# A change to a kernel

A Trainium2 kernel in raw Bass. Each change is traced through the code before it is run; then its result is given, and at the end why.

## The inputs

From the reference program:

~~~python
kernel_name = 'mk_hybrid_d2_jaxref_r8_9a4760'
~~~

The reference program's inputs, by name, type and shape:

~~~text
L0_attn_a_x: float32 [2, 512, 512]
L0_attn_a_Wq_d: float32 [512, 12]
L0_attn_a_bq_d: float32 [12]
L0_attn_a_W_qk: float32 [12, 128]
L0_attn_a_b_qk: float32 [128]
L0_attn_a_Wkv_d: float32 [512, 4]
L0_attn_a_bkv_d: float32 [4]
L0_attn_a_Wv_u: float32 [4, 512]
L0_attn_a_bv_u: float32 [512]
L0_attn_a_Wo: float32 [512, 512]
L0_attn_a_bo: float32 [512]
L0_attn_b_Wq: float32 [4096, 512]
L0_attn_b_Wkr: float32 [512, 512]
L0_attn_b_Wdk: float32 [512, 512]
L0_attn_b_Wupk: float32 [512, 512]
L0_attn_b_Wupv: float32 [1024, 512]
L0_attn_b_Wo: float32 [512, 4096]
L0_ffn_weight: float32 [512, 512]
L0_ffn_bias: float32 [512]
L0_ffn_lora_A: float32 [3, 16, 512]
L0_ffn_lora_B: float32 [3, 512, 16]
L0_ffn_lora_start_indices: int32 [4]
L1_attn_a_wq_a: float32 [192, 512]
L1_attn_a_q_norm_w: float32 [192]
L1_attn_a_wq_b: float32 [6144, 192]
L1_attn_a_wkv_a: float32 [128, 512]
L1_attn_a_kv_norm_w: float32 [64]
L1_attn_a_wkv_b: float32 [8192, 64]
L1_attn_a_wo: float32 [512, 4096]
L1_attn_b_qkv_w: float32 [512, 1536]
L1_attn_b_qkv_b: float32 [1536]
L1_attn_b_out_w: float32 [512, 512]
L1_attn_b_out_b: float32 [512]
L1_ffn_W_base: float32 [512, 512]
L1_ffn_b_base: float32 [512]
L1_ffn_W_router: float32 [8, 512]
L1_ffn_A: float32 [8, 16, 512]
L1_ffn_B: float32 [8, 512, 16]
~~~

## The kernel

This version passes the check below. Parts that the changes do not touch are left out, as marked.

~~~python
from contextlib import ExitStack
import numpy as np
import concourse.bass as bass
from concourse import mybir
F32 = mybir.dt.float32
F32R = mybir.dt.float32r
BF16 = mybir.dt.bfloat16
I32 = mybir.dt.int32
U16 = mybir.dt.uint16
U32 = mybir.dt.uint32
ALU = mybir.AluOpType
ACT = mybir.ActivationFunctionType
AX = mybir.AxisListType
P = 128
BATCH, SEQ, DIM = 2, 512, 512
TILES = BATCH * SEQ // P
QT = SEQ // P
KT = DIM // P
HEADS = 32
# ... lines 20 to 497 left out
def ffn1_chain(nc, m, d, prefix, project=False):
# ... lines 499 to 501 left out
    HALF = TILES // 2
# ... lines 503 to 505 left out
    with ExitStack() as ctx:
# ... lines 507 to 544 left out
        half = lambda x, q: x[:, HALF * q:HALF * (q + 1)]
# ... lines 546 to 568 left out
        def _(act):
# ... lines 570 to 586 left out
            def odds(q):
                act.wait_ge(s_gap, q + 1)
                act.activation(half(ratio, q), half(gap, q), ACT.Exp).then_inc(s_ratio, 1)
            def weighted_hi(q):
                act.wait_ge(s_turned, q + 1)
                act.activation(half(weightedT_hi, q), turned[:, :, :], ACT.Copy).then_inc(s_thi, 1)
# ... lines 593 to 653 left out
        def _(dve):
# ... lines 655 to 683 left out
            def choose(q):
                tiles = range(HALF * q, HALF * (q + 1))
                logit = half(routed, q)[:, :, ER:NA]
                numbers = expert_no[:, :].unsqueeze(1).broadcast_to([P, HALF, EXPERTS])
                by_expert = lambda x: half(x, q).broadcast_to([P, HALF, EXPERTS])
# ... lines 689 to 695 left out
                note(dve.tensor_copy(half(at1f, q), half(at1, q)[:, :, 0:1]))
                settle()
                note(dve.tensor_tensor(half(hot1, q), numbers, by_expert(at1f), ALU.is_equal))
                settle()
                note(dve.scalar_tensor_tensor(half(rest, q), half(hot1, q), -3.0e38, logit, ALU.mult, ALU.add))
# ... lines 701 to 704 left out
                dve.tensor_tensor(half(gap, q), half(top2, q)[:, :, 0:1], half(top1, q)[:, :, 0:1],
# ... lines 706 to 709 left out
                note(dve.tensor_copy(half(at2f, q), half(at2, q)[:, :, 0:1]))
                settle()
                note(dve.tensor_tensor(half(hot2, q), numbers, by_expert(at2f), ALU.is_equal))
            def share(q):
                tiles = range(HALF * q, HALF * (q + 1))
                by_expert = lambda x: half(x, q).broadcast_to([P, HALF, EXPERTS])
                dve.wait_ge(s_ratio, q + 1)
                note(dve.tensor_scalar(half(denom, q), half(ratio, q), 1.0, None, ALU.add))
                settle()
                note(dve.reciprocal(half(share1, q), half(denom, q)))
                settle()
                note(dve.tensor_tensor(half(share2, q), half(share1, q), half(ratio, q), ALU.mult))
                note(dve.tensor_tensor(half(hot1, q), half(hot1, q), by_expert(share1), ALU.mult))
                settle()
                note(dve.tensor_tensor(half(hot2, q), half(hot2, q), by_expert(share2), ALU.mult))
                settle()
                note(dve.tensor_tensor(half(combine, q), half(hot1, q), half(hot2, q), ALU.add))
# ... lines 727 to 732 left out
            def weighted_lo(q):
                dve.wait_ge(s_thi, q + 1)
                dve.tensor_tensor(half(weightedT_lo, q), turned[:, :, :], half(weightedT_hi, q).bitcast(F32),
# ... lines 736 to 818 left out
        def _(pe):
# ... lines 820 to 856 left out
            def base(t):
                if t >= 3:
                    pe.wait_ge(s_x, t - 2)
                for k in range(KT):
                    if t == 0:
                        pe.wait_ge(s_wlo, k + 1)
                    mm3(pe, y[t % 3][:, :], pair(xT_hi, xT_lo, slice(None), t, k), pair(w_hi, w_lo, slice(None), k),
# ... lines 864 to 872 left out
            def experts(t):
# ... lines 874 to 879 left out
                mm3(pe, y[t % 3][:, :], pair(weightedT_hi, weightedT_lo, slice(None), t), (wb_hi[:, :], wb_lo[:, :]),
# ... lines 881 to 927 left out
class Units:
    def __init__(self, n, per_turn, fills, together, vdim, causal=True, sum_in_v=False,
                 probs=None, o_sb=None, probsT_odd=None, score_banks=2):
# ... lines 931 to 938 left out
        if sum_in_v:
            self.recip = n.sb("recip", [P, BATCH, QT, together])
            self.o_sb = n.sb("o_sb", [P, BATCH, QT, P]) if o_sb is None else o_sb
# ... lines 942 to 944 left out
        if together == 1:
            self.probsT = n.sb("probsT", [P, 4, QT, P])
        else:
            shape = [P, QT, together, QT, P]
            self.probsT = [n.sb("probsT", shape), n.sb("probsT_odd", shape) if probsT_odd is None else probsT_odd]
# ... lines 950 to 953 left out
        self.s_pv, self.s_fill, self.s_hi, self.s_lo = [n.sem(k) for k in ("pv", "fill", "outhi", "outlo")]
    def pe_start(self, pe):
        for s in (self.s_scores, self.s_turned, self.s_pv, self.s_fill):
# ... lines 957 to 987 left out
    def times_v(self, pe, i, u, qt, fill, v_of):
        pe.wait_ge(self.s_copied[u % 2], done(i * (self.per_turn // 2) + u // 2))
        if qt == 0:
            pe.wait_ge(self.s_lo, done(i * self.fills + fill - len(self.out)))
        for k in range(self.keys(qt)):
            last = pe.matmul(self.out[fill % len(self.out)][:, qt, :], v_of(k), self.probsT[:, u % 4, k, :], start=k == 0,
                             stop=k == self.keys(qt) - 1)
        last.then_inc(self.s_fill if qt == QT - 1 else self.s_pv, 1)
# ... lines 996 to 998 left out
    def times_v_together(self, pe, i, h, fill, v_of):
        self.wait_probs(pe, i, h)
        pe.wait_ge(self.s_lo, done(i * self.fills + fill - len(self.out)))
        for k in range(QT):
            first = k if self.causal else 0
            for e in range(self.together):
                last = pe.matmul(self.out[fill % len(self.out)][e * self.vdim:(e + 1) * self.vdim, first:QT, :].rearrange(
                    "v t q -> v (t q)"), v_of(e, k), self.probsT[h % 2][:, k, e, first:QT, :].rearrange(
                    "p t q -> p (t q)"), start=k == 0, stop=k == QT - 1)
        last.then_inc(self.s_fill, 1)
    def back_to_tokens(self, pe, m, i, b, fill):
        pe.wait_ge(self.s_lo, done(i * self.fills + fill - 1))
        for qt in range(QT):
            last = pe.transpose(self.out[fill % len(self.out)][:, qt, :], self.o_sb[:, b, qt, :], m.ident[:, :])
# ... lines 1013 to 1033 left out
    def slot(self, u, qt):
        if self.together == 1:
            return self.probsT[:, u % 4, 0:self.keys(qt), :]
        return self.probsT[u // self.per_batch % 2][:, 0:self.keys(qt), u % self.together, qt, :]
# ... lines 1038 to 1043 left out
    def output(self, dve, i, b, fill):
        dve.wait_ge(self.s_fill, done(i * self.fills + fill))
        dve.tensor_copy(self.o_sb[:, b, :, :], self.out[fill % len(self.out)][:, :, :]).then_inc(self.s_lo, 1)
# ... lines 1047 to 1065 left out
class TwoPassUnits(Units):
    def __init__(self, n, fills, together, vdim, probsT_odd):
# ... lines 1068 to 1074 left out
        self.o_sb = n.sb("o_sb", [P, BATCH, QT, P])
        self.shifted = n.sb("shifted", [P, BATCH, QT, P], F32R)
        self.probsT = [n.sb("probsT", [P, QT, together, QT, P]), probsT_odd]
# ... lines 1078 to 1088 left out
    def of(self, i, b, u):
        return i * (BATCH * QT * self.together) + (b * (QT * self.together) + u)
    def score(self, pe, i, b, u, queries, keys):
        pe.wait_ge(self.s_max, done(self.of(i, b, u - 2)))
        pe.matmul(self.by_query[u % 2][:, :], queries, keys, start=True, stop=True).then_inc(self.s_scores, 1)
    def transpose_maxima(self, pe, m, i, b):
        pe.wait_ge(self.s_max, done(self.of(i, b, QT * self.together - 1)))
# ... lines 1096 to 1099 left out
    def score_by_key(self, pe, i, b, u, keys, rows):
        if u == 0:
            pe.wait_ge(self.s_shifted, done(i * BATCH + b))
        pe.wait_ge(self.s_exp, done(self.of(i, b, u - 2)))
        pe.matmul(self.by_key[u % 2][:, :], keys, self.shifted[rows, b, :, :].rearrange("p t q -> p (t q)"),
                  start=True, stop=True).then_inc(self.s_by_key, 1)
    def wait_probs(self, pe, i, b):
        pe.wait_ge(self.s_exp, done(self.of(i, b, QT * self.together - 1)))
    def maximum(self, dve, i, b, u, column):
        dve.wait_ge(self.s_scores, done(self.of(i, b, u)))
# ... lines 1110 to 1116 left out
    def exponential(self, act, i, b, u, fill):
        act.wait_ge(self.s_by_key, done(self.of(i, b, u)))
        act.wait_ge(self.s_fill, done(i * self.fills + fill - self.fills))
        act.activation(self.probsT[b][:, u // self.together, u % self.together, :, :].rearrange("p t q -> p (t q)"),
                       self.by_key[u % 2][:, :], ACT.Exp).then_inc(self.s_exp, 1)
def attn0a_block(nc, m, d, prefix):
    QLAT, KVLAT, HD = 12, 4, 16
    ROWS = 3 * KVLAT
    MAX_ROW, GROUP = ROWS, 32
    G, TURNS = 4, HEADS // 4
    STEPS = TURNS * BATCH
# ... lines 1128 to 1130 left out
    for step in range(STEPS + 1):
        if step >= 1:
            fills.append(("M", step - 1))
        if step + 1 < STEPS:
# ... lines 1135 to 1137 left out
    fills.append(("T", STEPS - 1))
    FILL = {f: at + 1 for at, f in enumerate(fills)}
    with ExitStack() as ctx:
# ... lines 1141 to 1158 left out
        values = n.sb("values", [P, TILES, HEADS, 2 * HD])
        negmax = n.sb("negmax", [P, 2, QT, P])
        recip = n.sb("recip", [P, 2, QT, G])
        o_sb = n.sb("o_sb", [P, 2, QT, P])
        probsT = [n.sb("probsT", [P, QT, G, QT, P]), m.probsT_odd]
# ... lines 1164 to 1170 left out
        s_aux, s_qpart, s_q, s_shifted = [n.sem(k) for k in ("aux", "qpart", "q", "shifted")]
        s_by_query, s_max, s_by_key, s_exp = [n.sem(k) for k in ("by_query", "max", "by_key", "exp")]
        s_pv, s_osb, s_recip, s_out = [n.sem(k) for k in ("pv", "osb", "recip", "tokens")]
        block = ctx.enter_context(nc.Block())
        LOADS = 6
        aux_flat = aux[:, :, :].rearrange("p t q -> p (t q)")
        @block.sync
        def _(sp):
            for dst, name in ((down[:, :, :], "a0_down"), (down_bias[:, :], "a0_down_bias"), (wqk[:, :], "a0_wqk"),
                              (wv[32:32 + KVLAT, :], "a0_wv"), (row_kind[:, :], "a0_row_kind")):
                src = d[name].rearrange("(k p) o -> p k o", p=P) if name == "a0_down" else d[name]
                sp.dma_start(dst, src).then_inc(s_load, 16)
            sp.dma_start(bv[:, :], d["a0_bv"].partition_broadcast(P)).then_inc(s_load, 16)
            sp.dma_start(out_bias[:, :], d["a0_bo"].partition_broadcast(P)).then_inc(s_out_bias, 16)
            sp.wait_ge(s_lo, 4)
            sp.wait_ge(s_lat, 4)
            m.prefetch(sp, 1, m.pre[1][:, :].rearrange("p (k o) -> p k o", k=KT),
                       d["ffn0_w"].rearrange("(k p) o -> p k o", p=P))
            sp.wait_ge(s_hi, 5)
            sp.wait_ge(s_kmix, 1)
            m.prefetch(sp, 0, m.pre[0][:, :].rearrange("p (k o) -> p k o", k=KT),
                       d["a0_wo"].rearrange("(k p) o -> p k o", p=P))
        @block.gpsimd
        def _(pool):
            pool.memset(negmax[:, :, :, :], 0.0).then_inc(s_ones, 1)
            pool.memset(values[:, :, :, HD:2 * HD], 0.0).then_inc(s_ones, 1)
            pool.wait_ge(s_ones, 2)
            pool.memset(values[:, :, :, HD:HD + 1], 1.0).then_inc(s_ones, 1)
            pool.wait_ge(s_out_bias, 16)
            for t in range(TILES):
                pool.tensor_tensor(m.x[:, t, :], m.x[:, t, :], out_bias[:, :], ALU.add).then_inc(s_biased, 1)
        @block.scalar
        def _(act):
            act.wait_ge(s_load, 16 * LOADS)
            act.activation(down_hi[:, :, :], down[:, :, :], ACT.Copy).then_inc(s_hi, 1)
            act.activation(wqk_hi[:, :], wqk[:, :], ACT.Copy).then_inc(s_hi, 1)
            act.activation(wv_hi[32:32 + KVLAT, :], wv[32:32 + KVLAT, :], ACT.Copy).then_inc(s_hi, 1)
            for g in range(4):
                act.wait_ge(s_lat, g + 1)
                act.activation(lat[:, g // 2, bass.ts(g % 2, SEQ)], proj[g % 2], ACT.Identity,
                               bias=down_bias[:, g // 2:g // 2 + 1]).then_inc(s_latev, 1)
            act.wait_ge(s_latev, 4)
            act.activation(lat_hi[:, :], lat[:, 1, :], ACT.Copy).then_inc(s_hi, 1)
            act.activation(key_part[:, :], lat[:, 0, :], ACT.Copy, scale=row_kind[:, 0:1]).then_inc(s_hi, 1)
            def signed_queries(step):
                act.wait_ge(s_aux, FILL["Q", step])
                if step >= 2:
                    act.wait_ge(s_q, step - 1)
                act.activation(query_part[:, step % 2, :], aux_flat, ACT.Copy, scale=row_kind[:, 2:3])\
                    .then_inc(s_qpart, 1)
            def exponential(step, u):
# ... lines 1222 to 1232 stand in the diff
            signed_queries(0)
            for step in range(STEPS + 2):
                for g in range(NG):
                    if g == 0 and step >= 2:
                        exponential(step - 2, NU - 2)
                        exponential(step - 2, NU - 1)
# ... lines 1239 to 1245 stand in the diff
        @block.vector
        def _(dve):
            for g, (lo, full, hi) in enumerate(((down_lo[:, :, :], down[:, :, :], down_hi[:, :, :]),
                                                (wqk_lo[:, :], wqk[:, :], wqk_hi[:, :]),
                                                (wv_lo[32:32 + KVLAT, :], wv[32:32 + KVLAT, :],
                                                 wv_hi[32:32 + KVLAT, :]))):
                dve.wait_ge(s_hi, g + 1)
                dve.tensor_tensor(lo, full, hi.bitcast(F32), ALU.subtract).then_inc(s_lo, 1)
            dve.wait_ge(s_hi, 4)
            dve.tensor_tensor(lat_lo[:, :], lat[:, 1, :], lat_hi[:, :].bitcast(F32), ALU.subtract).then_inc(s_lo, 1)
            dve.wait_ge(s_hi, 5)
            dve.scalar_tensor_tensor(keys[:, :], lat[:, 0, :], row_kind[:, 1:2], key_part[:, :].bitcast(F32),
                                     ALU.mult, ALU.add).then_inc(s_kmix, 1)
            for t in range(TILES):
                dve.wait_ge(s_vps, t + 1)
                dve.tensor_tensor(values[:, t, :, 0:HD], proj[t % 2].rearrange("p (h x) -> p h x", x=HD),
                                  bv[:, :].rearrange("p (h x) -> p h x", x=HD), ALU.add).then_inc(s_v, 1)
            def mix_queries(step):
                dve.wait_ge(s_qpart, step + 1)
                dve.scalar_tensor_tensor(queries[:, step % 2, :], aux_flat, row_kind[:, 3:4],
                                         query_part[:, step % 2, :].bitcast(F32), ALU.mult,
                                         ALU.add).then_inc(s_q, 1)
            def maximum(step, g):
                qt, a = divmod(g, 2)
                dve.wait_ge(s_by_query, NG * step + g + 1)
                if g == 0 and step >= 2:
                    dve.wait_ge(s_aux, FILL["M", step - 2])
                into = negmax[:, step % 2, qt, :].rearrange("p (j x) -> p j x", j=G)[:, 2 * a:2 * a + 2, MAX_ROW]
                dve.tensor_reduce(into, by_query[g % 2][:, :, :], AX.X, ALU.max, negate=True).then_inc(s_max, 1)
            def shift(step):
                dve.wait_ge(s_aux, FILL["M", step])
                if step >= 2:
                    dve.wait_ge(s_by_key, NU * (step - 1))
                dve.tensor_tensor(shifted[:, step % 2, :], aux_flat, queries[:, step % 2, :].bitcast(F32),
                                  ALU.add).then_inc(s_shifted, 1)
            def to_tokens(step):
                turn, b = divmod(step, BATCH)
                dve.wait_ge(s_aux, FILL["T", step])
                x = aux[:, :, :].rearrange("p t (g x) -> p t g x", g=G)
                dve.reciprocal(recip[:, step % 2, :, :], x[:, :, :, HD]).then_inc(s_recip, 1)
                dve.wait_ge(s_recip, step + 1)
                dve.tensor_tensor(m.tok[:, b * QT:(b + 1) * QT, bass.ts(turn, G * HD)].rearrange(
                    "p t (g x) -> p t g x", g=G), x[:, :, :, 0:HD],
                    recip[:, step % 2, :, :].unsqueeze(3).broadcast_to([P, QT, G, HD]), ALU.mult).then_inc(s_out, 1)
            mix_queries(0)
            dve.wait_ge(s_ones, 3)
            for step in range(STEPS + 2):
                for g in range(NG):
                    if step < STEPS:
                        maximum(step, g)
                    if g == 0 and 1 <= step <= STEPS:
                        shift(step - 1)
                    if g == 3 and step + 1 < STEPS:
# ... lines 1299 to 1302 left out
        def _(pe):
            pe.wait_ge(s_lo, 1)
            for g in range(4):
                if g >= 2:
                    pe.wait_ge(s_latev, g - 1)
                for k in range(KT):
                    last = mm3(pe, proj[g % 2], pair(down_hi, down_lo, slice(None), k, bass.ts(g // 2, P)),
                               pair(m.xnT_hi, m.xnT_lo, slice(None), k, bass.ts(g % 2, SEQ)),
                               start=k == 0, stop=k == KT - 1)
                last.then_inc(s_lat, 1)
            pe.wait_ge(s_lo, 4)
            pe.wait_ge(s_latev, 4)
            for t in range(TILES):
                if t >= 2:
                    pe.wait_ge(s_v, t - 1)
                mm3(pe, proj[t % 2], pair(lat_hi, lat_lo, slice(32, 32 + KVLAT), bass.ts(t, P)),
                    pair(wv_hi, wv_lo, slice(32, 32 + KVLAT)), start=True, stop=True).then_inc(s_vps, 1)
            def aux_free(fill):
                at = FILL[fill] - 2
                if at >= 0:
                    kind, step = fills[at]
                    pe.wait_ge({"Q": s_q, "M": s_shifted, "T": s_out}[kind], step + 1)
            def project_queries(step):
                turn, b = divmod(step, BATCH)
                aux_free(("Q", step))
                mm3(pe, aux_flat, pair(wqk_hi, wqk_lo, slice(None), bass.ts(turn, P)),
                    pair(lat_hi, lat_lo, slice(0, QLAT + 1), bass.ts(b, SEQ)), start=True, stop=True).then_inc(s_aux, 1)
            def turn_maxima(step):
                pe.wait_ge(s_max, NG * (step + 1))
                aux_free(("M", step))
                for qt in range(QT):
                    last = pe.transpose(aux[:, qt, :], negmax[:, step % 2, qt, :], m.ident[:, :])
                last.then_inc(s_aux, 1)
            def scores(step, g):
                qt, a = divmod(g, 2)
                b = step % BATCH
                if NG * step + g >= 2:
                    pe.wait_ge(s_max, NG * step + g - 1)
                if g == 0:
                    pe.wait_ge(s_q, step + 1)
                for e in range(2):
                    rows = slice(GROUP * (2 * a + e), GROUP * (2 * a + e + 1))
                    last = pe.matmul(by_query[g % 2][:, e, :], queries[rows, step % 2, bass.ts(qt, P)],
                                     keys[rows, bass.ts(b, SEQ)], start=True, stop=True)
                last.then_inc(s_by_query, 1)
            def scores_by_key(step, u):
                kt, j = divmod(u, G)
                b = step % BATCH
                if NU * step + u >= 2:
                    pe.wait_ge(s_exp, NU * step + u - 1)
                if u == 0:
                    pe.wait_ge(s_shifted, step + 1)
# ... lines 1355 to 1370 stand in the diff
                aux_free(("T", step))
                for qt in range(QT):
                    last = pe.transpose(aux[:, qt, :], o_sb[:, step % 2, qt, :], m.ident[:, :])
                last.then_inc(s_aux, 1)
            project_queries(0)
            pe.wait_ge(s_v, TILES)
            pe.wait_ge(s_kmix, 1)
            pe.wait_ge(s_ones, 3)
            for step in range(STEPS + 2):
                for g in range(NG):
                    if step < STEPS:
# ... lines 1382 to 1397 stand in the diff
                        back_to_tokens(step - 2)
def attn0b_block(nc, m, d, prefix):
    G, TURNS, HD, ROT = 4, 8, 128, 64
    filled = list(m.pre_count)
    PAIRS = 2
    TILES_ALL = TURNS * TILES
    ROUNDS = PAIRS * TILES_ALL
    HEADS_ALL = TURNS * BATCH * G
    LEAD = 5
    FIRST, LAST = -LEAD, TILES_ALL + 1
    KV_WEIGHTS = 5
    kinds = [("D", x) for x in range(8)]
    for x in range(8):
        kinds += [("R", x), ("V", x)]
    for x in range(8):
        kinds += [("N", x), ("V", 8 + x)]
    PROJ = {f: at for at, f in enumerate(kinds)}
    def head_of(c):
        i, rest = divmod(c, BATCH * G)
        return (i,) + divmod(rest, G)
    def place(r):
        at, p = divmod(r, PAIRS)
        i, t = divmod(at, TILES)
        return at, i, t // QT, t % QT, p
    with ExitStack() as ctx:
        n = Names(nc, ctx, prefix)
        dram = lambda name, shape, dt: nc.dram_tensor(f"{prefix}_{name}", shape, dt, kind="Internal").ap()
        keys_hi, keys_lo = [dram(f"keys_{k}", (TURNS, 2, 2, 32, BATCH * SEQ), F32R) for k in ("hi", "lo")]
        vals = dram("vals", (TILES, P, TURNS * HD), F32)
        with ExitStack() as first:
            take_sb = lambda name, shape, dt=F32: first.enter_context(nc.sbuf_tensor(f"{prefix}_{name}", shape, dt))
            w_hi, w_lo = take_sb("w_hi", [P, 2, KT, DIM], F32R), take_sb("w_lo", [P, 2, KT, DIM], F32R)
            cT_hi, cT_lo = take_sb("cT_hi", [P, KT, TILES * P], F32R), take_sb("cT_lo", [P, KT, TILES * P], F32R)
            cos_k, sin_k = take_sb("cos_k", [P, SEQ]), take_sb("sin_k", [P, SEQ])
            by_cos, by_sin = take_sb("by_cos", [P, 2, SEQ]), take_sb("by_sin", [P, 2, SEQ])
            part_hi, part_lo = take_sb("part_hi", [P, 2, SEQ], F32R), take_sb("part_lo", [P, 2, SEQ], F32R)
            v_out = take_sb("v_out", [P, 2, DIM])
        q_cos, q_sin = n.sb("q_cos", [P, 2, SEQ]), n.sb("q_sin", [P, 2, SEQ])
        qT_hi, qT_lo = n.sb("qT_hi", [P, G, BATCH, SEQ], F32R), n.sb("qT_lo", [P, G, BATCH, SEQ], F32R)
        kT_hi, kT_lo = n.sb("kT_hi", [P, BATCH, SEQ], F32R), n.sb("kT_lo", [P, BATCH, SEQ], F32R)
        v_now = n.sb("v_now", [P, BATCH, QT, HD])
        w_in = [pre[:, :].rearrange("p (k o) -> p k o", k=KT) for pre in m.pre]
        wo_in, wo_hi, wo_lo = w_in[1], n.sb("wo_hi", [P, G, DIM], F32R), n.sb("wo_lo", [P, G, DIM], F32R)
        probs = n.sb("probs", [P, 2, PAIRS, SEQ])
        probsT = n.sb("probsT", [P, 2, QT, G, P])
        oT_hi, oT_lo = n.sb("oT_hi", [P, 2, G, P], F32R), n.sb("oT_lo", [P, 2, G, P], F32R)
        negmax, sums, recip = [n.sb(k, [P, 2, PAIRS]) for k in ("negmax", "sums", "recip")]
        wq_in = w_in[0].rearrange("p k (g x) -> p k g x", g=G)
        wq_hi, wq_lo = n.sb("wq_hi", [P, KT, G, HD], F32R), n.sb("wq_lo", [P, KT, G, HD], F32R)
        q_raw = n.sb("q_raw", [P, SEQ])
# ... lines 1448 to 1463 left out
        s_scores, s_max, s_exp, s_recip, s_scaled, s_turned, s_pv, s_ohi, s_olo = [
# ... lines 1465 to 1477 left out
        def _(sp):
# ... lines 1479 to 1494 left out
            def load_values(i, b):
                if i >= 1:
                    sp.wait_ge(s_pv, TILES * (i - 1) + QT * (b + 1))
                sp.dma_start(v_now[:, b, :, :], vals[b * QT:(b + 1) * QT, :, bass.ts(i, HD)].rearrange(
# ... lines 1499 to 1501 left out
            for at in range(16):
                half, t = divmod(at, TILES)
# ... lines 1504 to 1507 left out
                sp.dma_start(vals[t, :, bass.ts(half, DIM)], v_out[:, at % 2, :]).then_inc(s_vals[at % 2], 16)
# ... lines 1509 to 1518 left out
        def _(pool):
            def store_keys(f):
                at = PART[f]
                kind, (mt, b) = f[0], divmod(f[1], BATCH)
                half = 0 if kind == "R" else 1
                for part, keys, done_by in ((part_hi, keys_hi, s_phi), (part_lo, keys_lo, s_plo)):
                    pool.wait_ge(done_by, at + 1)
                    for s in range(2):
                        pool.dma_start(keys[2 * mt:2 * mt + 2, s, half, :, bass.ts(b, SEQ)],
# ... lines 1528 to 1590 left out
        def _(act):
# ... lines 1592 to 1661 left out
            def copy_second(r):
                at, i, b, qt, p = place(r)
                act.wait_ge(s_turned, 2 * r + 2)
                if at >= 2:
                    act.wait_ge(s_pv, at - 1)
                act.activation(probsT[:, at % 2, 0:qt + 1, 2 * p + 1, :], turned[:, 1, 0:qt + 1, :], ACT.Copy).then_inc(
                    s_copied[1], 1)
            def output_hi(at):
                act.wait_ge(s_pv, at + 1)
# ... lines 1671 to 1706 left out
        def _(dve):
# ... lines 1708 to 1716 left out
            def rotate_key(f):
# ... lines 1718 to 1723 left out
                for into, of in ((slice(0, 64), slice(64, P)), (slice(64, P), slice(0, 64))):
                    dve.tensor_tensor(by_sin[into, at % 2, :], x[of], sin_k[of, :], ALU.mult).then_inc(s_krot, 1)
# ... lines 1726 to 1754 left out
            def rotate(c):
# ... lines 1756 to 1760 left out
                for into, of in ((slice(0, 64), slice(64, P)), (slice(64, P), slice(0, 64))):
                    dve.tensor_tensor(q_sin[into, c % 2, :], x[of], sin_q[of, :], ALU.mult).then_inc(s_rope, 1)
# ... lines 1763 to 1777 left out
            def copy_first(r):
                at, i, b, qt, p = place(r)
                dve.wait_ge(s_turned, 2 * r + 1)
                if at >= 2:
                    dve.wait_ge(s_pv, at - 1)
                dve.tensor_copy(probsT[:, at % 2, 0:qt + 1, 2 * p, :], turned[:, 0, 0:qt + 1, :]).then_inc(s_copied[0], 1)
# ... lines 1784 to 1819 left out
        def _(pe):
# ... lines 1821 to 1832 left out
            def project_keys_values(f):
# ... lines 1834 to 1840 left out
                weights = lambda k: pair(w_hi, w_lo, slice(None), which % 2, k, slice(None))
                for k in range(KT):
                    if kind == "V":
                        lhs = pair(cT_hi, cT_lo, slice(None), k, bass.ts(x % 8, P))
                        rhs = pair(w_hi, w_lo, slice(None), which % 2, k)
                    else:
                        mt, b = divmod(x, BATCH)
                        lhs = pair(w_hi, w_lo, slice(None), which % 2, k, bass.ts(mt, P))
                        rhs = pair(m.xnT_hi, m.xnT_lo, slice(None), k, bass.ts(b, SEQ)) if kind in "DR" else pair(
                            cT_hi, cT_lo, slice(None), k, bass.ts(b, SEQ))
# ... lines 1851 to 1854 left out
            def project_queries(c):
# ... lines 1856 to 1863 left out
                for k in range(KT):
                    last = mm3(pe, query_bank(c), pair(wq_hi, wq_lo, slice(None), k, j),
                               pair(m.xnT_hi, m.xnT_lo, slice(None), k, bass.ts(b, SEQ)), start=k == 0, stop=k == KT - 1)
                last.then_inc(s_c, 1)
            def project_output(at):
# ... lines 1869 to 1874 left out
                for j in range(G):
                    if at % TILES == 0:
                        pe.wait_ge(s_wolo, G * (at // TILES) + j + 1)
                    last = mm3(pe, aux[:, :], pair(oT_hi, oT_lo, slice(None), at % 2, j), pair(wo_hi, wo_lo, slice(None), j),
                               start=j == 0, stop=j == G - 1)
                last.then_inc(s_e, 1)
            def score(r):
# ... lines 1882 to 1888 left out
                keys = pair(kT_hi, kT_lo, slice(None), b, slice(0, width))
                for e in range(PAIRS):
                    queries = pair(qT_hi, qT_lo, slice(None), 2 * p + e, b, bass.ts(qt, P))
# ... lines 1892 to 1908 left out
            def times_v(at):
                i, t = divmod(at, TILES)
                b, qt = divmod(t, QT)
                for copied in s_copied:
                    pe.wait_ge(copied, PAIRS * (at + 1))
                if at >= 1:
                    pe.wait_ge(s_olo, at)
                if qt == 0:
                    pe.wait_ge(s_vload[b], 16 * (i + 1))
                for k in range(qt + 1):
                    last = pe.matmul(out[:, :, :].rearrange("v g q -> v (g q)"), v_now[:, b, k, :],
                                     probsT[:, at % 2, k, :, :].rearrange("p g q -> p (g q)"), start=k == 0, stop=k == qt)
                last.then_inc(s_pv, 1)
            for at in range(FIRST, LAST + 1):
# ... lines 1923 to 1931 left out
                if 1 <= at <= TILES_ALL:
                    times_v(at - 1)
# ... lines 1934 to 1937 left out
def attn1a_block(nc, m, d, prefix):
    G, TURNS = 4, HEADS // 4
    QLORA, LAT, ROT, HD = 192, 64, 64, 128
# ... lines 1941 to 1944 left out
    PAIRS = 2
# ... lines 1946 to 1949 left out
    SCALE = float(1.0 / np.sqrt(np.float32(HD + ROT)))
# ... lines 1951 to 1968 left out
    with ExitStack() as ctx:
# ... lines 1970 to 1975 left out
        probsT = [n.sb(f"probsT{i}", [P, QT, PAIRS, QT, P]) for i in range(2)]
# ... lines 1977 to 1986 left out
        wq_hi, wq_lo = n.sb("wq_hi", [P, 2, G, HD], F32R), n.sb("wq_lo", [P, 2, G, HD], F32R)
        part_a, part_b = n.sb("part_a", [P, 2, G * ROT]), n.sb("part_b", [P, 2, G * ROT])
        q_tok = n.sb("q_tok", [P, 2, G, HD])
# ... lines 1990 to 2009 left out
        s_scores, s_max, s_exp, s_turned, s_pv, s_recip, s_wide, s_row, s_on, s_ohi, s_olo = [
# ... lines 2011 to 2013 left out
        def half(y, heads, h):
# ... lines 2015 to 2051 left out
        def _(pool):
# ... lines 2053 to 2062 left out
            def add_rotated(i, t):
# ... lines 2064 to 2067 left out
                pool.tensor_tensor(q_tok[:, t % 2, :, LAT:HD], by_head(part_a[:, t % 2, :]), by_head(part_b[:, t % 2, :]),
# ... lines 2069 to 2089 left out
        def _(act):
# ... lines 2091 to 2107 left out
            def copy_second(r):
                i, b, pr, qt, h = place(r)
                act.wait_ge(s_turned, 2 * r + 2)
                if h >= 2:
                    act.wait_ge(s_pv, PV_STEPS * (h - 1))
                act.activation(probsT[h % 2][:, 0:qt + 1, 1, qt, :], turned[:, 0:qt + 1, :], ACT.Copy).then_inc(
# ... lines 2114 to 2138 left out
            def rotary_weights_hi(i):
# ... lines 2140 to 2142 left out
                for k, rows in ((0, P), (1, Q2)):
                    act.activation(wq_hi[0:rows, k, :, LAT:HD], wr_in[0:rows, k, :, :], ACT.Copy,
# ... lines 2145 to 2191 left out
        def _(dve):
# ... lines 2193 to 2202 left out
            def rotate_key(t):
# ... lines 2204 to 2207 left out
                for h in range(2):
                    dve.tensor_tensor(half(b, 1, h), half(x, 1, 1 - h), half(sin_k[:, t % QT, :], 1, h),
# ... lines 2210 to 2229 left out
            def copy_first(r):
                i, b, pr, qt, h = place(r)
                dve.wait_ge(s_turned, 2 * r + 1)
                if h >= 2:
                    dve.wait_ge(s_pv, PV_STEPS * (h - 1))
                dve.tensor_copy(probsT[h % 2][:, 0:qt + 1, 0, qt, :], turned[:, 0:qt + 1, :]).then_inc(s_copied[0], 1)
# ... lines 2236 to 2240 left out
            def rotate(i, t):
# ... lines 2242 to 2245 left out
                x = by_head(aux[FILL["C", i, t] % 2][:, :])[:, :, LAT:HD]
                dve.tensor_tensor(by_head(part_a[:, t % 2, :]), x, cos_q[:, t % QT, :].unsqueeze(1).broadcast_to([P, G, ROT]),
                                  ALU.mult).then_inc(s_rope, 1)
                for h in range(2):
                    dve.tensor_tensor(half(part_b[:, t % 2, :], G, h), x[:, :, (1 - h) * 32:(2 - h) * 32],
# ... lines 2251 to 2256 left out
            def rotary_weights_lo(i):
                dve.wait_ge(s_rhi, 2 * i + 2)
                for k, rows in ((0, P), (1, Q2)):
                    dve.scalar_tensor_tensor(wq_lo[0:rows, k, :, LAT:HD], wr_in[0:rows, k, :, :],
                                             q_norm[0:rows, k:k + 1], wq_hi[0:rows, k, :, LAT:HD].bitcast(F32),
# ... lines 2262 to 2275 left out
            def divide(i, h):
                dve.wait_ge(s_row, h + 1)
                dve.wait_ge(s_pv, PV_STEPS * (h + 1))
# ... lines 2279 to 2306 left out
        def _(pe):
            pe.wait_ge(s_walo, 1)
            for t in range(TILES):
                if t >= 2:
                    pe.wait_ge(s_acopy, t - 1)
                for k in range(KT):
                    last = mm3(pe, aux[t % 2][:, 0:NA], pair(m.xnT_hi, m.xnT_lo, slice(None), k, bass.ts(t, P)),
                               pair(wa_hi, wa_lo, slice(None), k), start=k == 0, stop=k == KT - 1)
# ... lines 2315 to 2358 left out
            def project_queries(i, t):
# ... lines 2360 to 2363 left out
                for k in range(2):
                    last = mm3(pe, aux[FILL["C", i, t] % 2][:, :], pair(latT_hi, latT_lo, slice(None), k, bass.ts(t, P)),
# ... lines 2366 to 2375 left out
            def project_output(i, t):
# ... lines 2377 to 2382 left out
                for pr in range(PAIRS):
                    last = mm3(pe, aux[FILL["E", i, t] % 2][:, :],
                               pair(oT_hi, oT_lo, slice(None), PAIRS * b + pr, bass.ts(qt, P)),
                               pair(wo_hi, wo_lo, slice(None), pr), start=pr == 0, stop=pr == PAIRS - 1)
# ... lines 2387 to 2393 left out
            def score(r):
# ... lines 2395 to 2400 left out
                keys = pair(latT_hi, latT_lo, slice(None), 2, bass.ds(b * SEQ, width))
                for e in range(PAIRS):
                    queries = pair(qT_hi, qT_lo, slice(None), 2 * pr + e, bass.ts(t, P))
# ... lines 2404 to 2421 left out
            def times_v(h, kts):
                b = h // PAIRS % BATCH
                if kts[0] == 0:
                    pe.wait_ge(s_copied[0], QT * (h + 1))
                    pe.wait_ge(s_copied[1], QT * (h + 1))
                    if h >= 1:
                        pe.wait_ge(s_on, h)
                for k in kts:
                    for e in range(PAIRS):
                        last = pe.matmul(out[e * LAT:(e + 1) * LAT, k:QT, :].rearrange("v t q -> v (t q)"),
                                         lat_tok[:, b * QT + k, QLORA:QLORA + LAT],
                                         probsT[h % 2][:, k, e, k:QT, :].rearrange("p t q -> p (t q)"),
                                         start=k == 0, stop=k == QT - 1)
                last.then_inc(s_pv, 1)
            for r in range(FIRST, LAST + 1):
# ... lines 2437 to 2446 left out
                if 0 <= h < GROUPS and step < PV_STEPS:
                    times_v(h, ((0,), (1,), (2, 3))[step])
# ... lines 2449 to 2459 left out
def attn1b_block(nc, m, d, prefix):
    G, TURNS, HD = 4, HEADS // 4, 16
    PAIRS, ROWS = 2, 64
    USED = 3 * HD
    STEPS = TURNS * BATCH
# ... lines 2465 to 2468 left out
    BY_KEY = [(0, (0,)), (0, (1,)), (0, (2,)), (0, (3,)), (1, (0,)), (1, (1,)), (1, (2,)), (1, (3,)),
# ... lines 2470 to 2473 left out
    for step in range(STEPS + 2):
        if 1 <= step <= STEPS:
# ... lines 2476 to 2481 left out
    with ExitStack() as ctx:
# ... lines 2483 to 2492 left out
        probsT = [n.sb("probsT", [P, QT, G, QT, P]), m.probsT_odd]
        shifted = n.sb("shifted", [P, 2, PAIRS, SEQ], F32R)
        o_sb = n.sb("o_sb", [P, 2, QT, P])
# ... lines 2496 to 2501 left out
        values = n.sb("values", [P, TILES, HEADS, 2 * HD])
# ... lines 2503 to 2520 left out
        s_pv, s_osb, s_recip, s_out = [n.sem(k) for k in ("pv", "osb", "recip", "tokens")]
# ... lines 2522 to 2524 left out
        def columns(step):
            return bass.ts(step // BATCH, G * HD)
        def tiles(step):
            b = step % BATCH
            return slice(b * QT, (b + 1) * QT)
# ... lines 2530 to 2549 left out
        def _(pool):
            pool.memset(negmax[:, :, :, :, :], 0.0).then_inc(s_zero, 1)
            pool.memset(values[:, :, :, HD:2 * HD], 0.0).then_inc(s_zero, 1)
            pool.wait_ge(s_zero, 2)
            pool.memset(values[:, :, :, HD:HD + 1], 1.0).then_inc(s_zero, 1)
# ... lines 2555 to 2570 left out
            def spread_out(i):
# ... lines 2572 to 2574 left out
                for copy in ((0, 1), (0, 2))[kind]:
                    pool.dma_start(into[:, copy * HD:(copy + 1) * HD, :], part_hi[:, i % 2, :]).then_inc(s_spread[i % 2], 16)
                copy = (2, 1)[kind]
                pool.wait_ge(s_lo, i + 1)
                pool.dma_start(into[:, copy * HD:(copy + 1) * HD, :], part_lo[:, i % 2, :]).then_inc(s_spread[i % 2], 16)
            def load(step):
                heads = slice(G * (step // BATCH), G * (step // BATCH) + G)
# ... lines 2582 to 2599 left out
            def keep_causal(step, kt):
                pool.wait_ge(s_exp, NU * step + EXP_OF_KT[kt])
                probs = probsT[step % 2][:, kt, :, kt, :]
                pool.affine_select(probs, probs, [[0, G], [1, P]], ALU.is_ge, zero, base=0,
                                   channel_multiplier=-1).then_inc(s_causal, 1)
            for step in range(STEPS):
                for kt in range(QT):
                    keep_causal(step, kt)
                if step + 3 < STEPS:
# ... lines 2609 to 2614 left out
        def _(act):
# ... lines 2616 to 2636 left out
            def exponential(step, u):
                kt, js = BY_KEY[u]
                width = (QT - kt) * P
                act.wait_ge(s_by_key, NU * step + u + 1)
                if u == 0 and step >= 2:
                    act.wait_ge(s_pv, QT * (step - 1))
                into = probsT[step % 2][:, kt, js[0]:js[-1] + 1:2, kt:QT, :].rearrange("p g t q -> p g (t q)")
                act.activation(into, by_key[u % 2][:, 0:len(js) * width].rearrange("p (g x) -> p g x", x=width),
                               ACT.Exp).then_inc(s_exp, 1)
            def output(step):
                act.wait_ge(s_pv, QT * (step + 1))
                if step >= 2:
                    act.wait_ge(s_aux, FILL["T", step - 2])
                act.activation(o_sb[:, step % 2, :, :], out[:, :, :], ACT.Copy).then_inc(s_osb, 1)
# ... lines 2651 to 2661 left out
            for step in range(STEPS + 2):
                for g in range(NG):
# ... lines 2664 to 2666 left out
                    if g >= 1 and 1 <= step <= STEPS:
                        exponential(step - 1, 2 * g - 2)
                        exponential(step - 1, 2 * g - 1)
                    if g == 2 and step >= 2:
                        output(step - 2)
        @block.vector
        def _(dve):
# ... lines 2674 to 2696 left out
            def take_values(t):
                dve.wait_ge(s_proj, NB + t + 1)
                dve.tensor_tensor(values[:, t, :, 0:HD], proj[t % 2].rearrange("p (h x) -> p h x", x=HD),
                                  bias_v[:, :].rearrange("p (h x) -> p h x", x=HD), ALU.add).then_inc(s_v, 1)
# ... lines 2701 to 2720 left out
            def to_tokens(step):
                dve.wait_ge(s_aux, FILL["T", step])
                x = aux[:, :, :].rearrange("p t (g x) -> p t g x", g=G)
                dve.reciprocal(recip[:, step % 2, :, :], x[:, :, :, HD]).then_inc(s_recip, 1)
                dve.wait_ge(s_recip, step + 1)
                dve.tensor_tensor(m.tok[:, tiles(step), columns(step)].rearrange("p t (g x) -> p t g x", g=G),
                                  x[:, :, :, 0:HD], recip[:, step % 2, :, :].unsqueeze(3).broadcast_to([P, QT, G, HD]),
# ... lines 2728 to 2739 left out
            for step in range(STEPS + 2):
                for g in range(NG):
                    if step < STEPS:
                        maximum(step, g)
                    if g == 0 and 1 <= step <= STEPS:
# ... lines 2745 to 2749 left out
        def _(pe):
            mask = m.mask[:, 1, :]
            def project(i):
# ... lines 2753 to 2757 left out
                for k in range(KT):
                    last = mm3(pe, proj[i % 2], pair(w_hi, w_lo, slice(None), kind, k, bass.ts(mt, P)),
                               pair(m.xnT_hi, m.xnT_lo, slice(None), k, bass.ts(b, SEQ)),
# ... lines 2761 to 2767 left out
            def project_values(t):
# ... lines 2769 to 2772 left out
                for k in range(KT):
                    last = mm3(pe, proj[t % 2], pair(m.xnT_hi, m.xnT_lo, slice(None), k, bass.ts(t, P)),
                               pair(w_hi, w_lo, slice(None), 0, k), start=k == 0, stop=k == KT - 1)
# ... lines 2776 to 2792 left out
            def scores(step, g):
# ... lines 2794 to 2800 left out
                for i, a in enumerate(range(PAIRS) if p is None else (p,)):
                    for e in range(2):
                        rows = slice(ROWS * e, ROWS * (e + 1))
# ... lines 2804 to 2815 left out
            def scores_by_key(step, u):
                kt, js = BY_KEY[u]
                width = (QT - kt) * P
                if NU * step + u >= 2:
                    pe.wait_ge(s_exp, NU * step + u - 1)
                if u in (0, 2):
                    pe.wait_ge(s_shifted, PAIRS * step + u // 2 + 1)
                for i, j in enumerate(js):
                    a, e = divmod(j, 2)
                    rows = slice(ROWS * e, ROWS * (e + 1))
                    last = pe.matmul(by_key[u % 2][:, i * width:(i + 1) * width],
                                     k_mix[rows, step % 3, a, bass.ts(kt, P)], shifted[rows, step % 2, a, kt * P:SEQ],
                                     start=True, stop=True)
                last.then_inc(s_by_key, 1)
            def times_v(step, kt):
                turn, b = divmod(step, BATCH)
                pe.wait_ge(s_causal, QT * step + kt + 1)
                if kt == 0 and step >= 1:
                    pe.wait_ge(s_osb, step)
                for j in range(G):
                    last = pe.matmul(out[2 * HD * j:2 * HD * (j + 1), kt:QT, :].rearrange("v t q -> v (t q)"),
                                     values[:, b * QT + kt, G * turn + j, :],
                                     probsT[step % 2][:, kt, j, kt:QT, :].rearrange("p t q -> p (t q)"),
                                     start=kt == 0, stop=kt == QT - 1)
                last.then_inc(s_pv, 1)
            def back_to_tokens(step):
                pe.wait_ge(s_osb, step + 1)
                aux_free(("T", step))
                for qt in range(QT):
                    last = pe.transpose(aux[:, qt, :], o_sb[:, step % 2, qt, :], m.ident[:, :])
# ... lines 2846 to 2858 left out
            for step in range(STEPS + 2):
                for g in range(NG):
                    if step < STEPS:
                        scores(step, g)
                    if g == 0 and step >= 2:
                        scores_by_key(step - 2, NU - 2)
                        scores_by_key(step - 2, NU - 1)
                    if g >= 1 and 1 <= step <= STEPS:
                        scores_by_key(step - 1, 2 * g - 2)
                        scores_by_key(step - 1, 2 * g - 1)
                    if step < STEPS:
                        hide_later(step, g)
                    if g == 0 and 1 <= step <= STEPS:
                        turn_maxima(step - 1)
                    if g < 3 and step >= 2:
                        times_v(step - 2, g + 1)
                    if g == 4 and step >= 2:
                        back_to_tokens(step - 2)
                    if g == 4 and 1 <= step <= STEPS:
                        times_v(step - 1, 0)
# ... lines 2879 to 2883 left out
    both = np.zeros((DIM, P), np.float32)
# ... lines 2885 to 2920 left out
class Model:
    def __init__(self, nc, ctx):
# ... lines 2923 to 2925 left out
        self.probsT_odd = ctx.enter_context(nc.sbuf_tensor("probsT_odd", [P, QT, 4, QT, P], F32))
# ... lines 2927 to 2942 left out
    def prefetch(self, eng, i, into, of):
        eng.dma_start(into, of).then_inc(self.s_pre[i], 16)
# ... lines 2945 to 2989 left out
    both, signed = np.concatenate([cos, cos], 1), np.concatenate([-sin, sin], 1)
# ... lines 2991 to 3032 left out
~~~

## The check

Each version is built for the chip and then run in the instruction-level simulator with its race detector on. The run must end, and the outputs must be finite and agree with the reference within bounds. A version can fail by a data race, a semaphore race, a deadlock, NaN or inf, wrong values, a read of memory that it has not written, or a refusal by the build. The simulator fills memory that was never written with NaN and refuses most reads of bytes that still belong to an earlier tile.

## Change 1, to the kernel above

~~~diff
--- before.py
+++ after.py
@@ -1222,11 +1222,11 @@
                 kt, j = divmod(u, G)
                 act.wait_ge(s_by_key, NU * step + u + 1)
                 if u == 0 and step >= 2:
-                    act.wait_ge(s_pv, QT * (step - 1))
+                    act.wait_ge(s_pv, 2 * QT * (step - 1))
                 act.activation(probsT[step % 2][:, kt, j, :, :].rearrange("p t q -> p (t q)"), by_key[u % 2][:, :],
                                ACT.Exp).then_inc(s_exp, 1)
             def output(step):
-                act.wait_ge(s_pv, QT * (step + 1))
+                act.wait_ge(s_pv, 2 * QT * (step + 1))
                 if step >= 2:
                     act.wait_ge(s_aux, FILL["T", step - 2])
                 act.activation(o_sb[:, step % 2, :, :], out[:, :, :], ACT.Copy).then_inc(s_osb, 1)
@@ -1239,7 +1239,7 @@
                     if g >= 1 and 1 <= step <= STEPS:
                         exponential(step - 1, 2 * g - 2)
                         exponential(step - 1, 2 * g - 1)
-                    if g == 2 and step >= 2:
+                    if g == 3 and step >= 2:
                         output(step - 2)
                     if g == 3 and step + 1 < STEPS:
                         signed_queries(step + 1)
@@ -1355,16 +1355,17 @@
                 rows = slice(GROUP * j, GROUP * (j + 1))
                 pe.matmul(by_key[u % 2][:, :], keys[rows, bass.ts(b * QT + kt, P)], shifted[rows, step % 2, :],
                           start=True, stop=True).then_inc(s_by_key, 1)
-            def times_v(step, kt):
+            def times_v(step, kt, half):
                 turn, b = divmod(step, BATCH)
                 pe.wait_ge(s_exp, NU * step + G * (kt + 1))
-                if kt == 0 and step >= 1:
+                if kt == 0 and half == 0 and step >= 1:
                     pe.wait_ge(s_osb, step)
+                of = slice(2 * half, 2 * half + 2)
                 for j in range(G):
-                    last = pe.matmul(out[2 * HD * j:2 * HD * (j + 1), :, :].rearrange("v t q -> v (t q)"),
+                    last = pe.matmul(out[2 * HD * j:2 * HD * (j + 1), of, :].rearrange("v t q -> v (t q)"),
                                      values[:, b * QT + kt, G * turn + j, :],
-                                     probsT[step % 2][:, kt, j, :, :].rearrange("p t q -> p (t q)"),
-                                     start=kt == 0, stop=kt == QT - 1)
+                                     probsT[step % 2][:, kt, j, of, :].rearrange("p t q -> p (t q)"),
+                                     start=kt == 0 and half == 0, stop=kt == QT - 1 and half == 1)
                 last.then_inc(s_pv, 1)
             def back_to_tokens(step):
                 pe.wait_ge(s_osb, step + 1)
@@ -1382,16 +1383,20 @@
                         scores(step, g)
                     if g == 0 and step >= 2:
                         scores_by_key(step - 2, NU - 2)
+                    if g >= 1 and 1 <= step <= STEPS:
+                        scores_by_key(step - 1, 2 * g - 2)
+                    if g < 4 and step >= 2:
+                        times_v(step - 2, 2 + g // 2, g % 2)
+                    if g >= 5 and 1 <= step <= STEPS:
+                        times_v(step - 1, (g - 4) // 2, g % 2)
+                    if g == 0 and step >= 2:
                         scores_by_key(step - 2, NU - 1)
                     if g >= 1 and 1 <= step <= STEPS:
-                        scores_by_key(step - 1, 2 * g - 2)
                         scores_by_key(step - 1, 2 * g - 1)
+                    if g == 4 and 1 <= step <= STEPS:
+                        times_v(step - 1, 0, 0)
                     if g == 0 and 1 <= step <= STEPS:
                         turn_maxima(step - 1)
-                    if g in (0, 2) and step >= 2:
-                        times_v(step - 2, 2 + g // 2)
-                    if g in (4, 6) and 1 <= step <= STEPS:
-                        times_v(step - 1, (g - 4) // 2)
                     if g == 2 and step + 1 < STEPS:
                         project_queries(step + 1)
                     if g == 5 and step >= 2:
~~~

### Trace

1. The diff, in its order.
- ACT `exponential`: the reuse wait on `s_pv` becomes `2 * QT * (step - 1)`. It guards `probsT[step % 2]`.
- ACT `output`: the wait on `s_pv` becomes `2 * QT * (step + 1)`. It guards the PSUM tile `out`.
- ACT loop: `output(step - 2)` moves from g == 2 to g == 3, ahead of `signed_queries(step + 1)`.
- PE `times_v`: gains `half`. Each call covers two of the four query tiles, `of = slice(2 * half, 2 * half + 2)`, with new `start` and `stop` conditions and one `s_pv` increment per call.
- PE loop: `times_v` is spread over every g and placed between the two `scores_by_key` calls. `(0, 0)` comes after the second of them at g == 4.

2. Constants. `maximum` uses `divmod(g, 2)` over QT = 4 tiles, which gives NG = 8. `scores_by_key` uses `divmod(u, G)` with G = 4, which gives NU = 16. The loop agrees: g = 1..7 issues u = 0..13, and g = 0 of the next trip issues 14 and 15.

3. Does each attention step get all eight (kt, half) calls once, in order? For attention step s, at outer trip s+1:
- g=4 gives (0,0);
- g=5 gives `(5-4)//2` = 0, half 1;
- g=6 gives (1,0) and g=7 gives (1,1).

At outer trip s+2, g=0..3 gives `2 + g // 2, g % 2` = (2,0), (2,1), (3,0), (3,1). That is eight calls in ascending kt. The last attention step, STEPS-1, ends at outer trip STEPS+1, g=3, inside `range(STEPS + 2)`. `s_pv` therefore rises by 8 per attention step, equal to `2 * QT`.

4. Do the changed `s_pv` counts mean what they guard? `output(0)` waits for 8, which is the (3,1) call of step 0. `exponential(2, 0)` waits for 8, so every read of `probsT[0]` by step 0 is over before it is rewritten. `exponential(3, 0)` waits for 16, the end of step 1. All increments come from PE matmuls, which the Trainium skill's TensorE page says complete in program order, so the last matmul's increment covers the earlier ones. Any other waiter with an old count would break, but the printed waits on this block's `s_pv` are only these two. Lines 1299 to 1302 are left out; the printed definitions of the DVE helpers they can call contain no `s_pv` wait.

5. Accumulation flags: `start=kt == 0 and half == 0`. The (0,1) call writes columns 256..511 of `out` with `start` false. Does it add the previous step's result? The old matmul wrote `out[..., :, :]` as 4 * 128 = 512 fp32 in a single instruction, so the tile's row is exactly one 2 KiB bank. Output partitions are 32j..32j+31, because `2 * HD` = 32, so each j owns one quadrant. The Trainium skill's PSUM page states that a `first_mm` matmul clears the written-bits over the whole bank times the quadrants it writes, even columns it does not write. Hence (0,0) for j clears the bits of columns 256..511 in quadrant j. Between (0,0) at g=4 and (0,1) at g=5 the PE issues `scores(step, 5)` and `scores_by_key(step - 1, 8)`, which write `by_query` and `by_key`, not `out`. So (0,1) finds the bits clear and overwrites, and sets them.

6. Do later calls lose a partial sum? (1,0) through (3,1) have `start` false, and no second `start` reaches that bank and quadrant until the next attention step's (0,0). Every column gets one overwrite and three additions. A `start` on (0,1) would have cleared the first half's bits; the condition excludes it. ACT writes nothing to `out`.

7. `stop` is true only at (3,1), so the half-0 columns never see it. Is the read by `output` affected? The PSUM page says the last-matmul flag has no observable effect. The passing `attn1b_block` shows that the check accepts such a read: its kt = 3 matmul with `stop` covers only tile 3, while `output` copies all tiles.

8. Operand shapes. `out[32j:32j+32, of, :]` flattens to 256 contiguous fp32, at byte offset 0 or 1024 of the bank. `probsT[step % 2][:, kt, j, of, :]` is [128, 2, 128], which flattens to 256 contiguous columns. The stationary operand is still [128, 32]. All three are legal and match.

9. Are probabilities ready? (kt, half) waits `NU * step + G * (kt + 1)`. For kt = 2 that is 12 exponentials, u = 0..11, and `u` runs kt-major, so all four heads of kt = 0..2 are written. Both halves use the same count, which covers all query tiles.

10. Could the interleaving stall? At outer trip 2:
- g=0: `scores_by_key(0, 14)` needs `s_exp` 13; `times_v(0, 2, 0)` needs 12; `scores_by_key(0, 15)` needs 14. ACT's trip 1, g=7 gives exponentials through u=13, so 14 are met without anything later on PE.
- g=2: `times_v(0, 3, 0)` needs 16, which ACT reaches at g=0 from by-key 14 and 15, both already issued by PE.
- g=6 (attention step 1): (1,0) needs 16 + 8; u=7 was issued at g=4.

At g=0 `turn_maxima` now follows `times_v(step - 2, 2, 0)`. That call waits only on earlier exponentials, not on `s_shifted`, so no cycle forms through `shift`.

11. ACT at g == 3 runs exponentials u = 4 and 5 of step-1, then `output(step - 2)`. PE at g=3 issues `scores`, by-key 4, (3,1), by-key 5. By-key 5 needs only exponential u=3, from g=2. So exponential 5 is fed, then `output` has its 8(step-1) counts. Had `output` stayed at g == 2, it would have preceded exponentials 6 and 7 only, with (3,1) still reachable; the move is consistent either way.

12. Does delaying `signed_queries(step + 1)` behind `output` close a loop? DVE needs `s_qpart` for `mix_queries(step + 1)`, whose call site is presumably among the omitted lines. PE reaches (3,1) at g=3 needing `scores(step, 3)`, which waits `s_max` 8*step + 2, that is maximum g=1, earlier than DVE's `g == 3` branch. The aux fill order stays M at g=0, Q at g=2, T at g=5, so the `FILL` numbers hold.

13. Reuse of `out`: (0,0) of attention step s waits `s_osb` s, so `output(s - 1)` has read the bank. For s=1 at outer trip 2, g=4, ACT produced that at trip 2, g=3. The (0,1) call has no such wait but stands behind (0,0) on the in-order PE. `back_to_tokens(step - 2)` at g=5 also waits for `s_osb`. No PE write and ACT read of that bank overlap.

14. No fault was found. The riskiest new access is the (0,1) write without `start`; it is closed by `start=kt == 0 and half == 0` together with the bank-wide clearing of bits. A small doubt remains over the left-out declarations and DVE calls. The forecast is a pass.

Verdict before the run: it passes the check (chance of passing: 92 in 100).

### Result

The version passed the check. It also gave the right result on a Trainium2 chip.

## Why change 1 passed

A near version failed with a data race:

~~~text
PsumBankConflict: PSUM bank conflict (core 0): Activation READ(attn0a_out) and the earlier PE WRITE(attn0a_out) both use PSUM bank 7, partitions 0-31, and nothing orders them: the earlier instruction is PE instruction #214 and engine Activation is only synchronized with PE instructions through #207.
Prior Instruction I-1684 :  PE Matmult wait:S[attn0a_exp]>=16 out=[dt.float32@attn0a_out_set+256:[[512, 32], [1, 256]]] in=[dt.float32@attn0a_probsT_set+6400:[[8192, 128], [1, 256]], dt.float32@attn0a_values_set+3072:[[8192, 128], [1, 32]]] start_tensor_calc=False stop_tensor_calc=True tile_size=(128, 32) tile_position=(0, 0) 
[cut]
~~~

From that version to this one (the hunks that bear on the fault; 3 others are left out):

~~~diff
--- before.py
+++ after.py
@@ -1226,10 +1226,9 @@
                 act.activation(probsT[step % 2][:, kt, j, :, :].rearrange("p t q -> p (t q)"), by_key[u % 2][:, :],
                                ACT.Exp).then_inc(s_exp, 1)
-            def output(step, half):
-                act.wait_ge(s_pv, 2 * QT * step + 2 * (QT - 1) + half + 1)
+            def output(step):
+                act.wait_ge(s_pv, 2 * QT * (step + 1))
                 if step >= 2:
                     act.wait_ge(s_aux, FILL["T", step - 2])
-                act.activation(o_sb[:, step % 2, 2 * half:2 * half + 2, :], out[:, 2 * half:2 * half + 2, :],
-                               ACT.Copy).then_inc(s_osb, 1)
+                act.activation(o_sb[:, step % 2, :, :], out[:, :, :], ACT.Copy).then_inc(s_osb, 1)
             signed_queries(0)
             for step in range(STEPS + 2):
@@ -1241,6 +1240,6 @@
                         exponential(step - 1, 2 * g - 2)
                         exponential(step - 1, 2 * g - 1)
-                    if g in (2, 3) and step >= 2:
-                        output(step - 2, g - 2)
+                    if g == 3 and step >= 2:
+                        output(step - 2)
                     if g == 3 and step + 1 < STEPS:
                         signed_queries(step + 1)
@@ -1360,6 +1359,6 @@
                 turn, b = divmod(step, BATCH)
                 pe.wait_ge(s_exp, NU * step + G * (kt + 1))
-                if kt == 0 and step >= 1:
-                    pe.wait_ge(s_osb, 2 * (step - 1) + half + 1)
+                if kt == 0 and half == 0 and step >= 1:
+                    pe.wait_ge(s_osb, step)
                 of = slice(2 * half, 2 * half + 2)
                 for j in range(G):
~~~

The likeliest break is ACT reading `out` while PE still writes it. The old matmul wrote 512 fp32, one bank, and the changed code writes it in two 256-column halves. Each attention step now makes eight `times_v` calls, each adding one to `s_pv`, and `act.wait_ge(s_pv, 2 * QT * (step + 1))` admits `output` only after (3,1), the last write.

The near version split `output`. For step 0, half 0, its wait came to 7, met after (3,0), while (3,1) was still to write. The message shows that write: offset 256, 256 columns, `attn0a_exp` >= 16, PE #214, against an Activation READ of `attn0a_out` in bank 7, partitions 0-31. The reader is likely `output(0, 0)`; its instruction is not printed. The columns are disjoint, which does not help: the deciding rule, from the Trainium skill's PSUM page and borne out by the message, is that two engines may not access one bank and quadrant together, whatever the columns.

The near version's `s_osb` wait also let (0,0) start after half 0 alone was copied, with the half-1 read possibly running; not run. Here `pe.wait_ge(s_osb, step)` waits for the one whole read. Sums survive because `start` is true only for (0,0), whose clearing covers the bank in each quadrant; (0,1) then overwrites.

The trace in hindsight. The forecast was right. Steps 3 and 4 decided it: eight calls per attention step, so a wait for 8 means (3,1) has completed. Steps 5 and 13 closed the accumulation flags and the reuse of the bank.

Step 11 is false where it says an `output` left at g == 2 "would have preceded exponentials 6 and 7 only". At g == 2 it follows exponentials 2 and 3 and precedes 4 and 5 as well as all later ones.

Step 12 guessed at the call site of `mix_queries`, and its claim about `FILL` leans on a fill list partly left out. The pass settles both doubts for the simulator, and the chip run gave the right result.

To carry over. When one PSUM accumulation is split by columns within a bank, check that the other engine's read waits for the last write to that bank and quadrant, not only to its own columns, and that no second `start` reaches it while a part begun earlier still accumulates.
